# A change to a kernel

A Trainium2 kernel in raw Bass. Each change is traced through the code before it is run; then its result is given, and at the end why.

## The inputs

From the reference program:

~~~python
kernel_name = 'mk_flamingo_gated_d2_seqx_r8_786ae6'
~~~

The reference program's inputs, by name, type and shape:

~~~text
x: float32 [16, 56, 128]
ctx_1024: float32 [16, 1500, 128]
mask_BxS2_ff1: float32 [16, 1500]
mask_BxS2_if1: int32 [16, 1500]
g_xattn: float32 [2]
g_ffn: float32 [2]
L0_xattn_wq: float32 [128, 128]
L0_xattn_wk: float32 [128, 128]
L0_xattn_wv: float32 [128, 128]
L0_xattn_ln_gamma: float32 [128]
L0_xattn_ln_beta: float32 [128]
L0_xattn_dense_w: float32 [128, 128]
L0_xattn_dense_b: float32 [128]
L0_ffn_w_gate: float32 [512, 128]
L0_ffn_w_up: float32 [512, 128]
L0_ffn_w_down: float32 [128, 512]
L1_xattn_W_q: float32 [128, 128]
L1_xattn_b_q: float32 [128]
L1_xattn_W_k: float32 [128, 128]
L1_xattn_b_k: float32 [128]
L1_xattn_W_v: float32 [128, 128]
L1_xattn_b_v: float32 [128]
L1_xattn_W_o: float32 [128, 128]
L1_xattn_b_o: float32 [128]
L1_ffn_gate_w: float32 [8, 128]
L1_ffn_w1: float32 [512, 8, 128]
L1_ffn_b1: float32 [8, 512]
L1_ffn_w2: float32 [128, 8, 512]
L1_ffn_b2: float32 [8, 128]
~~~

## The kernel

This version passes the check below. Parts that the changes do not touch are left out, as marked.

~~~python
from contextlib import ExitStack
import concourse.bass as bass
from concourse import mybir
ALU = mybir.AluOpType
ACT = mybir.ActivationFunctionType
AX = mybir.AxisListType
F32 = mybir.dt.float32
BF16 = mybir.dt.bfloat16
I32 = mybir.dt.int32
B, S, D = 16, 56, 128
S2 = 1500
H, DK = 16, 8
T, TK = 12, 125
GT, NG = 4, 3
NT = B // 2
HALF = 64
ND = B * S // 128
COLS = NT * 128
INNER = 512
FC = INNER // 128
E = 8
HQ = H * S
# ... lines 23 to 25 left out
KCW = S2 // KC
# ... lines 27 to 29 left out
NPAIR = H // 2
SLOTS = 2 * NG
KVW = D + H
# ... lines 33 to 76 left out
    i, par = at
# ... lines 78 to 91 left out
    i, par = at
# ... lines 93 to 113 left out
    i, par = at
# ... lines 115 to 121 left out
def loads(b, par, n=1):
# ... lines 123 to 135 left out
def build(nc, xh, ctxT, m0, m1, gates, rows, bq, bk, wkv0, wq0, dense0, wg0, wu0, wd0, wq1, wk1, wv1, wo1,
          gatew, w1, b1, w2, b2, bv, ident_in, hmask_in, hmask1_in, pmask_in,
          rank_in, out):
    with ExitStack() as ctx:
        def sb(name, shape, dt=F32):
            return ctx.enter_context(nc.sbuf_tensor(name, shape, dt))
        sems = {}
        def sem(name):
            if name not in sems:
                sems[name] = ctx.enter_context(nc.semaphore(name))
            return sems[name]
# ... lines 147 to 150 left out
        xT = sb("xT", [128, COLS])
        qT = sb("qT", [128, COLS])
# ... lines 153 to 159 left out
        hmask = sb("hmask", [128, H])
        hmask1 = sb("hmask1", [128, H])
        pmask = sb("pmask", [128, 2])
        bv_sb = sb("bv_sb", [128, 1])
        bvb = sb("bvb", [128, 128])
        rank = sb("rank", [128, NT, E])
        eps_ln = sb("eps_ln", [128, 1])
        eps_in = sb("eps_in", [128, 1])
        gate_sb = sb("gate_sb", [128, 4])
        th = sb("th", [128, 4])
        row = sb("row", [128, 4, D])
        GAMMA, BETA, DENSE_B, B_O = range(4)
        gmask = sb("gmask", [128, D])
        bmask = sb("bmask", [128, D])
        wkv = sb("wkv", [128, 2, D])
        wkv_mean = sb("wkv_mean", [128, 2])
        wq0_sb = sb("wq0_sb", [128, D])
        dense_sb = sb("dense_sb", [128, D])
        bq_sb = sb("bq_sb", [128, 1])
        bk_sb = sb("bk_sb", [128, 1])
        wq1_sb = sb("wq1_sb", [128, D])
        wk1_sb = sb("wk1_sb", [128, D])
        wv1_sb = sb("wv1_sb", [128, D])
        wo1_sb = sb("wo1_sb", [128, D])
        em = sb("em", [128, B * T])
        em2 = sb("em2", [128, B * T])
        emcat = sb("emcat", [128, B * T, 3])
        mi = sb("mi", [128, B * T], I32)
        keep = sb("keep", [128, B * T])
        kscale = sb("kscale", [128, B * T])
        kbias = sb("kbias", [128, B * T])
        kept = sb("kept", [128, B])
# ... lines 192 to 198 stand in the diff
        arena = sb("arena", [128, 8264])
        KN = arena[:, 0:3072].rearrange("p (s t d) -> p s t d", s=6, t=GT)
        VN = arena[:, 3072:6216].rearrange("p (s t d) -> p s t d", s=6, t=GT)
        SQ = arena[:, 6216:8264].rearrange("p (s n) -> p s n", s=2)
        hT = arena[:, 0:2 * FC * B * S].rearrange("p (s c n) -> p s c n", s=2, c=FC)
        wgu = sb("wgu", [128, 2, INNER])
        wdn = sb("wdn", [128, FC, D])
        wgub = sb("wgub", [128, 2, INNER], BF16)
        wdnb = sb("wdnb", [128, FC, D], BF16)
        wabs = sb("wabs", [128, 3])
        wmean = sb("wmean", [128, 3])
        wscale = sb("wscale", [128, 3])
        xqb = sb("xqb", [128, 2, D], BF16)
        xqT = sb("xqT", [128, 2, 128], BF16)
        wg2 = sb("wg2", [128, 3])
        mhalf = sb("mhalf", [128, 1])
        spare = sb("spare", [128, 1])
        amax = sb("amax", [128, NT])
        qs = sb("qs", [128, NT])
        cg = sb("cg", [128, NT])
        cu = sb("cu", [128, NT])
        cd = sb("cd", [128, NT])
        silu = sb("silu", [128, 2, INNER])
        lin = xn[:, 0:2, :]
        nrm = xn[:, 2:4, :]
        rowsT = xn[:, 4:6, :]
        qrest = xn[:, 6:8, :]
        t0b = t0[:].rearrange("p t d -> p (t d)").bitcast(BF16)
        hqb = t0b[:, 0:2 * INNER].rearrange("p (s n) -> p s n", s=2)
        hqT = t0b[:, 2 * INNER:4 * INNER].rearrange("p (s c n) -> p s c n", s=2, c=FC)
        KP = [[sb(f"KP{n}_{k}", [128, S2], BF16) for k in range(3)] for n in range(2)]
        krest = kvall[:, :, :].rearrange("p b n -> p (b n)")[:, 0:S2]
# ... lines 231 to 236 left out
        Qb = [sb(f"Qb{n}", [128, H, S], BF16) for n in range(2)]
# ... lines 238 to 261 left out
        ps = ctx.enter_context(nc.psum_tensor("ps", [128, 8, 512], F32))
# ... lines 263 to 265 left out
        def nd_place(t):
            return (2, KVW * t) if t < 2 else ((t - 2) // 3, KVW * ((t - 2) % 3))
        mixed = nc.dram_tensor("mixed", (B, H * S, DK), F32, kind="Internal").ap()
# ... lines 269 to 271 left out
        def bc(ap, n, shape):
            return ap.unsqueeze(n).broadcast_to(shape)
        def x_of(n):
            return x[:].rearrange("p t d -> p (t d)")[:, bass.ds(n * D, D)]
        @block.sync
        def _(sp):
# ... lines 278 to 285 left out
            def load_ctx0(b, par, wait):
                if wait:
                    sp.wait_ge(sem("y_ready"), NG * (b - 1))
                sp.dma_start(cT[par][:], ctxT[:, bass.ds(b * S2, S2)]).then_inc(sem(f"ctx0_in{par}"), 16)
# ... lines 290 to 301 left out
            for par in range(2):
                sp.wait_ge(sem("y_ready"), NG * (B - 1 + par))
                sp.dma_start(cT[par][:], ctxT[:, S2 * par:S2 * par + S2]).then_inc(sem(f"ctx1_in{par}"), 16)
            def mix_out(tiles, done):
                for i in tiles:
                    for par in range(2):
                        sp.dma_start(mixed[2 * i + par].rearrange("(h s) e -> s h e", h=H),
                                     att[HALF * par:HALF * par + S, i, :].rearrange("s (h e) -> s h e", h=H)
                                     ).then_inc(sem(done), 16)
            def mix_in(tiles, done):
                for par in range(2):
                    sp.dma_start(att[HALF * par:HALF * par + S, tiles, :],
# ... lines 314 to 323 left out
            def load_ctx1(at):
                w, par = 2 * at[0] + at[1], at[1]
                sp.wait_ge(sem("side_ready"), filled(prev(at), "V2"))
                sp.dma_start(cT[par][:], ctxT[:, bass.ds((w + 2) * S2, S2)]).then_inc(sem(f"ctx1_in{par}"), 16)
# ... lines 328 to 351 left out
            def experts(i):
                for par in range(2):
                    e = 2 * i + par
                    first = isinstance(i, int) and i == 0
                    if not first:
                        sp.wait_ge(sem("h_ready"), 8 * (e - 1))
                    sp.dma_start(w1_sb[par], w1[:, bass.ds(e * INNER, INNER)]).then_inc(sem(f"w1_in{par}"), 16)
                    sp.dma_start(b1_sb[par][:], b1[:, bass.ds(e * FC, FC)]).then_inc(sem(f"b1_in{par}"), 16)
                    if not first:
                        sp.wait_ge(sem("down_ready"), 2 * (e - 1))
                    sp.dma_start(w2_sb[par], w2[:, bass.ds(e * INNER, INNER)]).then_inc(sem(f"w2_in{par}"), 16)
            experts(0)
            for ready, count, src, flat, dst, name in (("e_var", NT, x, x_flat, xd, "xd"),
                                                       ("pg_ready", 1, pg, pg_flat, pgd[:], "pgd")):
                sp.wait_ge(sem(ready), count)
                for par in range(2):
                    sp.dma_start(flat.rearrange("(i two s) d -> two s i d", two=2, s=S)[par],
                                 src[HALF * par:HALF * par + S, :, :]).then_inc(sem(name + "_out"), 16)
# ... lines 370 to 379 left out
        def _(pe):
            def transpose_tiles(src, bank, done):
                for t in range(NT):
                    ins = nc.tensor.transpose(bank4(bank)[:, t, :], src[:, t, :], ident[:])
                    if t % 4 == 3:
                        ins.then_inc(sem(done), 1)
            def project_tiles(lhs, ready, w, bank, done):
                for t in range(NT):
                    if t % 4 == 0:
                        pe.wait_ge(sem(ready), t // 4 + 1)
                    ins = nc.tensor.matmul(bank4(bank)[:, t, :], lhs[:, 128 * t:128 * t + 128], w,
                                           start=True, stop=True)
                ins.then_inc(sem(done), 1)
            pe.wait_ge(sem("x_in"), 32)
            pe.wait_ge(sem("ln_done"), 1)
            transpose_tiles(xn, 0, "xT0_ps")
            pe.wait_ge(sem("setup_in"), 80)
            project_tiles(xT, "xT0_ready", wq0_sb[:], 2, "q0_ps")
            def y_group(b, par, g, first):
                n = NG * b + g
                if g == 0:
                    pe.wait_ge(sem(f"ctx0_in{par}"), loads(b, par))
                if first:
                    if g == 0:
                        pe.wait_ge(sem("wkv_ready"), 1)
                    if g == 2:
                        pe.wait_ge(sem("q0T_ready"), 2)
                else:
                    pe.wait_ge(sem("kn_ready"), n - 2)
                    pe.wait_ge(sem("vn_ready"), n - 2)
                for t in range(GT):
                    c0 = (GT * g + t) * TK
                    ins = nc.tensor.matmul(ps2[0:TK, 1024 * g + 256 * t:1024 * g + 256 * t + 256],
                                           cT[par][:, c0:c0 + TK], wkv[:].rearrange("p k d -> p (k d)"),
                                           start=True, stop=True)
                ins.then_inc(sem("y_ready"), 1)
            def kv_group(b, par, g, first):
# ... lines 417 to 422 stand in the diff
                s6 = NG * par + g
                for t in range(GT):
                    ins = nc.tensor.matmul(ps[:, 6 + par, 0:D + 2], KN[0:TK, s6, t, :], VN[0:TK, s6, t, 0:D + 2],
                                           start=(g == 0 and t == 0), stop=(g == NG - 1 and t == GT - 1))
                ins.then_inc(sem("kv_done"), 1)
            pe.sem_inc(sem("kv_done"), SLOTS)
            y_group(0, 0, 0, True)
            pe.wait_ge(sem("q0_ready"), 1)
            transpose_tiles(t0, 4, "q0T_ps")
            for g in range(1, NG):
                y_group(0, 0, g, True)
            def numerators(batches):
# ... lines 435 to 443 stand in the diff
                for g in range(NG):
                    y_group(2 * i + 1, 1, g, False)
                    kv_group(2 * i, 0, g, first)
                for g in range(NG):
                    if not last:
# ... lines 449 to 455 stand in the diff
                    name, = names(n, earlier)
                    at0 = at if name in units(at) else prev(at)
                    if bank_of(at0, name) != bank:
                        pe.wait_ge(sem(free_of(at0, name)), emptied(at0, name))
                z = slot(n)
                unit = unit.split(".")[0]
                psb = ps[:, bank, :].bitcast(BF16)
                if unit == "AT":
                    pe.wait_ge(sem("mix_in0" if n < 2 else "mix_in1"), 32)
                    return nc.tensor.transpose(ps[:, bank, 0:D], att[:, n, :], ident[:])
                if unit == "DE":
                    has_freed("AT")
                    return nc.tensor.matmul(ps[:, bank, 0:D], rowsT[:, z, :], dense_sb[:], start=True, stop=True)
                if unit == "XT":
                    pe.wait_ge(sem("xq_ready"), n + 1)
                    return nc.tensor.transpose(psb[:, 0:D], xqb[:, z, :], identb[:])
                if unit in "GU":
                    if unit == "G":
                        if fixed(n) and n == 0:
                            pe.wait_ge(sem("wq_ready"), 1)
                        has_freed("XT")
                    return nc.tensor.matmul(ps[:, bank, :], xqT[:, z, :], wgub[:, "GU".index(unit), :],
                                            start=True, stop=True)
                if unit == "HT":
                    pe.wait_ge(sem("hq_ready"), n + 1)
                    for c in range(FC):
                        ins = nc.tensor.transpose(psb[:, 128 * c:128 * c + 128], hqb[:, z, 128 * c:128 * c + 128],
                                                  identb[:])
                    return ins
                if unit == "DN":
# ... lines 486 to 488 left out
                    for c in range(FC):
                        ins = nc.tensor.matmul(ps[:, bank, 0:D], hqT[:, z, c, :], wdnb[:, c, :],
                                               start=(c == 0), stop=(c == FC - 1))
                    return ins
                if unit == "LT":
                    pe.wait_ge(sem("xn_ready"), n + 1)
                    return nc.tensor.transpose(ps[:, bank, 0:D], nrm[:, z, :], ident[:])
                has_freed("LT")
                return nc.tensor.matmul(ps[:, bank, 0:D], wq1_sb[:], rowsT[:, z, :], start=True, stop=True)
            def fill(at, unit, b, par):
                bank = bank_of(at, unit)
# ... lines 500 to 502 left out
                if unit[0] == "K":
# ... lines 504 to 508 left out
                    ins = nc.tensor.matmul(ps[:, bank, 0:KCW], wk1_sb[:], cT[par][:, KCW * k:KCW * k + KCW],
                                           start=True, stop=True)
                elif unit[0] == "V":
                    g = int(unit[1])
                    for t in range(GT):
                        c0 = (GT * g + t) * TK
                        ins = nc.tensor.matmul(ps[0:TK, bank, 128 * t:128 * t + 128], cT[par][:, c0:c0 + TK],
                                               wv1_sb[:], start=True, stop=True)
                elif unit[:2] == "MX":
# ... lines 518 to 522 left out
                    ins = nc.tensor.matmul(ps[:, bank, 0:KCW], q[:, 128 * c:128 * c + 128],
                                           KP[par][0][:, KCW * k:KCW * k + KCW], start=True, stop=True)
                elif unit.split(".")[0] in CHAIN:
                    ins = chain(at, unit, b, bank)
                elif unit == "SH":
                    pe.wait_ge(sem("mneg_ready"), b + 1)
                    for c in range(CH):
                        for k in range(2):
                            lo, hi = max(128 * c, HQ2 * k), min(128 * c + 128, HQ2 * k + HQ2)
                            if lo < hi:
                                r = ONES + 32 * k
                                ins = nc.tensor.matmul(ps[r:r + 1, bank, lo - HQ2 * k:hi - HQ2 * k],
                                                       mneg[:, c:c + 1], identb[:, lo - 128 * c:hi - 128 * c],
                                                       start=True, stop=True)
                elif unit == "OT":
                    pe.wait_ge(sem("o_ready"), b + 1)
                    wanted = ident[:].rearrange("p (q n) -> p q n", q=4)
                    for c in range(2):
                        for k in range(2):
                            lhs, at0 = O[:, PAIRW * c + S * k:PAIRW * c + S * k + S], OTW * (2 * c + k) + DK * (1 - k)
                            lo = (DK + 1) * k
                            ins = nc.tensor.matmul(ps[HALF * par:HALF * par + S, bank, at0:at0 + 4 * (DK + 1)],
                                                   lhs, wanted[:, :, lo:lo + DK + 1], start=True, stop=True)
                elif unit == "FT":
                    pe.wait_ge(sem("an_ready"), 2 * b + 2)
                    ins = nc.tensor.transpose(ps[:, bank, 0:D], an[:], ident[:])
                elif unit == "FO":
                    ins = nc.tensor.matmul(ps[:, bank, 0:D], anT[:], wo1_sb[:], start=True, stop=True)
                else:
                    pe.wait_ge(sem("xe_ready"), b + 1)
                    ins = nc.tensor.transpose(ps[:, bank, 0:D], xe[:], ident[:])
# ... lines 554 to 560 stand in the diff
            pe.wait_ge(sem("kept_ready"), 1)
            nc.tensor.matmul(ps[:, 7, 0:B], onesf[0:TK, :], kept[0:TK, :], start=True, stop=True)
            nc.tensor.matmul(ps[:, 7, 128:128 + D], bvb[:], wo1_sb[:], start=True, stop=True,
                             skip_group_check=True).then_inc(sem("kept_ps"), 1)
            def both(*of):
                for u in of:
                    for n in range(2):
                        fill(BEFORE, f"{u}.{n}", n, 0)
            fill(BEFORE, "K2", 0, 0)
            pe.wait_ge(sem("att0_ready"), 2)
            both("AT", "DE")
            for unit in ("V0", "V1"):
                fill(BEFORE, unit, 0, 0)
            both("XT", "G", "U")
            fill(BEFORE, "V2", 0, 0)
            both("HT", "DN")
            for n in range(2):
                fill(BEFORE, f"LT.{n}", n, 0)
                fill(BEFORE, f"Q1.{n}", n, 0)
            def scores(at, t, k, first):
                b, par = 2 * at[0] + at[1], at[1]
                n = b * T + t
                if t == 0 and k == 0:
                    pe.wait_ge(sem(f"stacked{par}"), loads(b, par, 2 * STACK))
                    pe.wait_ge(sem(free_of(prev(at), "SH")), emptied(prev(at), "SH"))
                if k == 0 and not (first and t < 2):
                    pe.wait_ge(sem("p_ready"), n - 1)
                for p in range(4 * k, 4 * k + 4):
                    c0 = S2 * p + TK * t
                    ins = nc.tensor.matmul(ps[:, 2 * (t % 2) + k, PAIRW * (p % 4):PAIRW * (p % 4) + PAIRW],
                                           KS[par][:, c0:c0 + 128], QS[par][:, PAIRW * p:PAIRW * p + PAIRW],
# ... lines 592 to 594 left out
            def weigh(b, par, t, first):
                n = b * T + t
                pe.wait_ge(sem("p_ready"), n + 1)
                if t == 0 and not (first and par == 0):
                    pe.wait_ge(sem("o_ready"), b)
                for p in range(NPAIR):
                    r, c = PW * (p % 4), PAIRW * (p // 4)
                    ins = nc.tensor.matmul(ps[r:r + PW, 7, c:c + PAIRW], Vp[par][0:TK, t, p, :],
                                           P[t % 2][0:TK, PAIRW * p:PAIRW * p + PAIRW],
                                           start=(t == 0 and p < 4), stop=(t == T - 1), skip_group_check=True)
                ins.then_inc(sem("pv_done"), 1)
            def window(at, first_pair):
# ... lines 607 to 614 left out
                first = first_pair and par == 0
                for t in range(T):
                    scores(at, t, 0, first)
                    units_at(t, 0)
                    scores(at, t, 1, first)
# ... lines 620 to 622 left out
                    elif not first:
# ... lines 624 to 640 left out
            for t in range(NT):
                ins = nc.tensor.matmul(ps[:, 6, E * t:E * t + E], xT[:, 128 * t:128 * t + 128], gw_sb[:],
                                       start=True, stop=True)
            ins.then_inc(sem("logit_ps"), 1)
            def up(e, par, first):
                pe.wait_ge(sem(f"w1_in{par}"), loads(e, par))
                xv = xT[:].rearrange("p (b q) -> p b q", q=HALF)
                for c in range(FC):
                    for k in range(2):
                        u = 2 * c + k
                        if not (first and u < 4):
# ... lines 652 to 654 left out
            def down(e, par, first):
                pe.wait_ge(sem(f"w2_in{par}"), loads(e, par))
                pe.wait_ge(sem("h_ready"), 8 * e + 8)
                for k in range(2):
                    if not first:
                        pe.wait_ge(sem("moe_done"), 2 * e + k - 3)
                    for t in range(min(4, ND - 4 * k)):
                        for c in range(FC):
                            lhs = hT[:, par, c, 512 * k + 128 * t:512 * k + 128 * t + 128]
                            ins = nc.tensor.matmul(ps[:, 4 + 2 * par + k, 128 * t:128 * t + 128], lhs,
                                                   w2_sb[par][:, c, :], start=(c == 0), stop=(c == FC - 1),
                                                   skip_group_check=True)
# ... lines 667 to 678 left out
            def pair2(i):
                fixed = isinstance(i, int)
                first, last = fixed and i == 0, fixed and i == E // 2 - 1
                up(2 * i + 1, 1, False)
                if first:
                    second_biases()
                down(2 * i, 0, first)
                if not last:
                    up(2 * i + 2, 0, False)
                if first:
                    pe.wait_ge(sem("b2_done"), 1)
                down(2 * i + 1, 1, first)
            in_pairs(pe, pair2, E // 2)
        @block.scalar
        def _(act):
            def ln_std(n, eps):
                act.wait_ge(sem("ln_var"), n)
                nc.scalar.activation(sd[:], mv[:, :, 1], ACT.Sqrt, bias=eps[:]).then_inc(sem("ln_std"), 1)
            def copy_halves(dst, bank, done, ready):
                for k in range(2):
                    act.wait_ge(sem(done), k + 1)
                    nc.scalar.copy(dst[:, 512 * k:512 * k + 512], ps[:, bank + k, :]).then_inc(sem(ready), 1)
            def fill_ones(n, lo, hi):
                nc.scalar.copy(KSF[n][:, lo:hi], two_ones[:].broadcast_to([128, hi - lo])).then_inc(sem(f"ks{n}_ready"), 1)
            act.wait_ge(sem("setup_done"), 1)
            fill_ones(0, 0, KSW // 2 + 1)
            ln_std(1, eps_ln)
            copy_halves(xT, 0, "xT0_ps", "xT0_ready")
            ln_std(2, eps_in)
            copy_halves(qT, 4, "q0T_ps", "q0T_ready")
            def square(b, par, g, first_pair):
                n, k = NG * b + g, NG * par + g
                act.wait_ge(sem("y_ready"), n + 1)
                if not (first_pair and k < 2):
                    act.wait_ge(sem("ss_ready"), n - 1)
                nc.scalar.activation(SQ[0:TK, k % 2, :], ps2[0:TK, 1024 * g:1024 * g + 1024], ACT.Square,
                                     scale=float(D) ** -0.5).then_inc(sem("sq_ready"), 1)
            def deviation(n, k):
                act.wait_ge(sem("ss_ready"), n + 1)
                nc.scalar.activation(sdk[0:TK, k % 2, :], ss[0:TK, k % 2, :], ACT.Sqrt,
                                     bias=eps_in[0:TK, :]).then_inc(sem("sdk_ready"), 1)
            def values(n, k):
                act.wait_ge(sem("kn_ready"), n + 1)
                act.wait_ge(sem("emc_ready"), n + 1)
                for t in range(GT):
                    c0 = 1024 * (k % NG) + 256 * t + D
# ... lines 725 to 730 stand in the diff
                    for g in range(NG):
# ... lines 732 to 742 stand in the diff
                g = int(unit[1])
                act.wait_ge(sem("side_ready"), filled(at, unit))
                if g == 0 and not (fixed(b) and b < 2):
                    act.wait_ge(sem("pv_done"), T * (b - 1))
                nc.scalar.copy(Vp[par][0:TK, GT * g:GT * g + GT, :, 1:1 + 2 * DK],
                               ps[0:TK, bank_of(at, unit), :].rearrange("p (t j d) -> p t j d", t=GT, j=NPAIR)
                               ).then_inc(sem("side_free"), 1)
            def key_part1(at, unit, b, par):
                k = int(unit[1])
                act.wait_ge(sem("side_ready"), filled(at, unit))
                if k == 0 and not (fixed(b) and b == 0):
                    act.wait_ge(sem("kp3_ready"), b)
                cols = slice(KCW * k, KCW * k + KCW)
                nc.scalar.activation(krest[:, cols], ps[:, bank_of(at, unit), 0:KCW],
                                     ACT.Identity, bias=bk_sb[:]).then_inc(sem("side_free"), 1)
                act.wait_ge(sem("side_free"), emptied(at, unit))
                nc.scalar.copy(KP[par][0][:, cols], krest[:, cols]).then_inc(sem("kp1_ready"), 1)
            def key_part2(b, par):
                act.wait_ge(sem("rest_ready"), KC * (b + 1))
                nc.scalar.copy(KP[par][1][:], krest).then_inc(sem("kp2_ready"), 1)
            def chain(at, unit, n):
                bank, free = bank_of(at, unit), sem(free_of(at, unit))
                act.wait_ge(sem(kind(unit) + "_ready"), filled(at, unit))
                z = slot(n)
                unit = unit.split(".")[0]
                psb = ps[:, bank, :].bitcast(BF16)
                if unit in ("AT", "LT"):
                    nc.scalar.copy(rowsT[:, z, :], ps[:, bank, 0:D]).then_inc(free, 1)
                elif unit == "XT":
                    nc.scalar.copy(xqT[:, z, :], psb[:, 0:D]).then_inc(free, 1)
                elif unit == "G":
                    act.wait_ge(sem("cg_ready"), n + 1)
                    nc.scalar.activation(silu[:, z, :], ps[:, bank, :], ACT.Tanh,
                                         scale=cg[:, z:z + 1]).then_inc(sem("tanh_ready"), 1)
                elif unit == "HT":
                    nc.scalar.copy(hqT[:, z, :, :].rearrange("p c n -> p (c n)"), psb[:, 0:INNER]).then_inc(free, 1)
                elif unit == "Q1":
                    if not (fixed(n) and n < 2):
                        act.wait_ge(sem("q_ready"), 2 * n)
                    nc.scalar.activation(QP[0][:, z, :], ps[:, bank, 0:D], ACT.Identity,
# ... lines 783 to 791 left out
            act.wait_ge(sem("nd_ready"), 2)
# ... lines 793 to 805 left out
            def exponentials(b, par, t, first):
                n = b * T + t
                act.wait_ge(sem("sc_ready"), n + 1)
                if not (first and t < 2):
# ... lines 810 to 812 left out
                nc.scalar.activation(P[t % 2][0:TK, :].rearrange("p (k n) -> p k n", k=2), src, ACT.Exp,
                                     scale=kscale[0:TK, bass.ds(n, 1)],
                                     bias=kbias[0:TK, bass.ds(n, 1)]).then_inc(sem("p_ready"), 1)
            def take_sums(at, b):
# ... lines 817 to 819 left out
                nc.scalar.copy(O[:], ps[:, 7, 0:2 * PAIRW]).then_inc(sem("o_ready"), 1)
            def mixed_rows(at):
                act.wait_ge(sem("side_ready"), filled(at, "FT"))
                nc.scalar.copy(anT[:], ps[:, 6, 0:D]).then_inc(sem("side_free"), 1)
            def normed_rows(at, n):
                act.wait_ge(sem("side_ready"), filled(at, "ET"))
                nc.scalar.copy(seen[:], eps_ln[:])
                nc.scalar.copy(xT[:, bass.ds(n * D, D)], ps[:, 6, 0:D]).then_inc(sem("side_free"), 1)
# ... lines 828 to 874 left out
        def _(pool):
# ... lines 876 to 885 left out
            def keys(b, par, g, first):
                n, k = NG * b + g, NG * par + g
                pool.wait_ge(sem("kv_done"), n + 1)
                pool.wait_ge(sem("rk_ready"), n + 1)
                nc.gpsimd.tensor_tensor(VN[0:TK, k, :, D:D + 3], emcat[0:TK, bass.ds(b * T + GT * g, GT), :],
# ... lines 891 to 893 left out
                nc.gpsimd.tensor_tensor(kn, kn, bc(row[0:TK, GAMMA, :], 1, [TK, GT, D]),
                                        ALU.mult).then_inc(sem("kg_ready"), 1)
                pool.wait_ge(sem("kg_ready"), n + 1)
                nc.gpsimd.tensor_tensor(kn, kn, bc(row[0:TK, BETA, :], 1, [TK, GT, D]),
                                        ALU.add).then_inc(sem("kb0_ready"), 1)
            def pair(i):
                for par in range(2):
                    for g in range(NG):
# ... lines 902 to 913 left out
            def masked(par, n):
                z = slot(n)
                nc.gpsimd.tensor_tensor(Qb[par][:], bc(QP[0][:, z, HALF * par:HALF * par + S], 1, [128, H, S]),
                                        bc(hmask1[:], 2, [128, H, S]), ALU.mult).then_inc(sem("qb_ready"), 1)
            def queries(b, par, n, at):
# ... lines 919 to 925 left out
                for k in range(3):
                    ins = nc.gpsimd.tensor_tensor(QD[par][k][:], bc(QP[k][:, z, HALF * par:HALF * par + S], 1,
                                                                    [128, 2, S]),
                                                  bc(pmask[:], 2, [128, 2, S]), ALU.mult)
                ins.then_inc(sem("q_ready"), 1)
            def deviation(n, j):
                z = slot(n)
                pool.wait_ge(sem("c_var"), turn(n, j, 3))
                nc.gpsimd.tensor_tensor(sd[:, z:z + 1], mv[:, z, 1:2], (eps_ln if j else eps_in)[:], ALU.add).then_inc(sem("eps_added"), 1)
                pool.wait_ge(sem("eps_added"), turn(n, j, 3))
                nc.gpsimd.tensor_tensor(rstd[:, z:z + 1], sd[:, z:z + 1], mhalf[:], ALU.pow).then_inc(sem("rstd_ready"), 1)
            def biased(n):
                nc.gpsimd.tensor_tensor(x_of(n), x_of(n), bmask[:], ALU.add).then_inc(sem("bo_added"), 1)
            def last_deviation(n):
                pool.wait_ge(sem("e_var"), n + 1)
                nc.gpsimd.tensor_tensor(sd[:, 2:3], mv[:, 2, 1:2], eps_ln[:], ALU.add).then_inc(sem("e_added"), 1)
# ... lines 942 to 959 left out
            def pair1(i):
                chained = not (fixed(i) and i >= CHAIN_PAIRS)
                first = fixed(i) and i == 0
# ... lines 963 to 966 left out
                if not first:
# ... lines 968 to 972 left out
                if not first:
# ... lines 974 to 986 left out
        def _(dve):
            v = nc.vector
            steps = [0]
            def step(ins):
                steps[0] += 1
                ins.then_inc(sem("dve_step"), 1)
                dve.wait_ge(sem("dve_step"), steps[0])
            def layernorm(n, src, dst, signal=None):
                for t in range(NT):
                    ins = v.bn_stats(stats[:, t, :], src[:, t, :])
                step(ins)
# ... lines 998 to 1001 left out
                step(v.reciprocal(rstd[:], sd[:]))
                for t in range(NT):
                    ins = v.tensor_scalar(dst[:, t, :], src[:, t, :], mv[:, t, 0:1], rstd[:, t:t + 1],
                                          ALU.subtract, ALU.mult)
                if signal:
                    ins.then_inc(sem(signal), 1)
                else:
                    step(ins)
            def rows_of(k):
                return bc(row[:, k, :], 1, [128, NT, D])
            v.memset(onesf[:], 1.0)
            v.memset(eps_ln[:], EPS_LN)
            v.memset(eps_in[:], EPS_IN)
            v.memset(mhalf[:], -0.5)
            v.memset(two_ones[:], TWO_ONES)
            v.memset(an[:], 0.0)
            v.memset(att[:], 0.0).then_inc(sem("setup_done"), 1)
            dve.wait_ge(sem("x_in"), 32)
            layernorm(1, x, xn, "ln_done")
            step(v.tensor_copy(identb[:], ident[:]))
            dve.wait_ge(sem("wkv_in"), 16)
            step(v.tensor_reduce(wkv_mean[:], wkv[:], AX.X, ALU.add, negate=True))
            step(v.tensor_scalar(wkv_mean[:], wkv_mean[:], 1.0 / D, None, ALU.mult))
            for k in range(2):
                ins = v.tensor_scalar(wkv[:, k, :], wkv[:, k, :], wkv_mean[:, k:k + 1], None, ALU.add)
            ins.then_inc(sem("wkv_ready"), 1)
            dve.wait_ge(sem("setup_in"), 80)
            step(v.tensor_tensor(em2[0:TK, :], em[0:TK, :], em[0:TK, :], ALU.mult))
            v.tensor_copy(emcat[0:TK, :, 0], em2[0:TK, :])
            v.tensor_copy(emcat[0:TK, :, 2], em2[0:TK, :])
            v.memset(rk[:], 1.0)
            v.tensor_copy(emcat[0:TK, :, 1], em[0:TK, :]).then_inc(sem("em_ready"), 1)
# ... lines 1034 to 1040 stand in the diff
            step(v.tensor_tensor(t0[:], t0[:], rows_of(GAMMA), ALU.mult))
            step(v.tensor_tensor(t0[:], t0[:], rows_of(BETA), ALU.add))
            v.tensor_scalar(t0[:], t0[:], 0.0, EPS_IN, ALU.max, ALU.add).then_inc(sem("q0_ready"), 1)
            def norms(n, k):
                dve.wait_ge(sem("sq_ready"), n + 1)
                v.tensor_reduce(ss[0:TK, k % 2, :], SQ[0:TK, k % 2, :].rearrange("p (j d) -> p j d", d=D),
                                AX.X, ALU.add).then_inc(sem("ss_ready"), 1)
            def keys(b, n, k, first_pair):
                g = k % NG
                dve.wait_ge(sem("sdk_ready"), n + 1)
                if not (first_pair and k < 2):
                    dve.wait_ge(sem("emc_ready"), n - 1)
                r = rk[0:TK, k % 2, :, :]
                v.reciprocal(r[:, :, 0:4:3], sdk[0:TK, k % 2, :].rearrange("p (t j) -> p t j", j=2)
                             ).then_inc(sem("rk_ready"), 1)
                dve.wait_ge(sem("rk_ready"), n + 1)
                dve.wait_ge(sem("kv_done"), n + 1)
                y = ps2[0:TK, 1024 * g:1024 * g + 1024].rearrange("p (t n) -> p t n", t=GT)[:, :, 0:D]
                v.tensor_tensor(KN[0:TK, k, :, :], y, bc(r[:, :, 0], 2, [TK, GT, D]),
                                ALU.mult).then_inc(sem("kn_ready"), 1)
            def relu(n, k):
                dve.wait_ge(sem("kb0_ready"), n + 1)
                kn = KN[0:TK, k, :, :]
# ... lines 1064 to 1076 stand in the diff
                    b = 2 * i + par
                    for g in range(NG):
                        n, k = NG * b + g, NG * par + g
                        norms(n, k)
                        if not (first and k < 2):
                            relu(n - 2, (k - 2) % SLOTS)
                        if g == 0 and not first:
                            state(b - 2, par)
                        keys(b, n, k, first)
            in_pairs(dve, pair, B // 2)
            last = NG * B - 1
            relu(last - 1, SLOTS - 2)
            state(B - 2, 0)
            relu(last, SLOTS - 1)
            def nd(t):
                bank, c = nd_place(t)
                return ps[:, bank, c:c + KVW]
            def normalise(tiles):
                for t in tiles:
                    ins = v.tensor_scalar(xn[:, t, 0:H], nd(t)[:, D:KVW], EPS_IN, None, ALU.add)
                step(ins)
                lo, hi = tiles[0], tiles[-1] + 1
                step(v.reciprocal(xn[:, lo:hi, H:2 * H], xn[:, lo:hi, 0:H]))
                for t in tiles:
                    ins = v.tensor_tensor(att[:, t, :].rearrange("p (h d) -> p h d", h=H),
                                          nd(t)[:, 0:D].rearrange("p (h d) -> p h d", h=H),
                                          bc(xn[:, t, H:2 * H], 2, [128, H, DK]), ALU.mult)
                ins.then_inc(sem("att0_ready"), 1)
            dve.wait_ge(sem("nd_ready"), 1)
            normalise(range(0, 2))
            state(B - 1, 1)
            def add_beta(lo, hi):
                step(v.tensor_tensor(x[:, lo:hi, :], x[:, lo:hi, :], bc(bmask[:], 1, [128, hi - lo, D]), ALU.add))
            dve.wait_ge(sem("late_in"), LATE)
            v.tensor_scalar(bvb[:], onesf[:], bv_sb[:], None, ALU.mult)
            v.tensor_reduce(wabs[:, 0:2], wgu[:], AX.X, ALU.add, apply_absolute_value=True)
            v.tensor_reduce(wabs[:, 2:3], wdn[:].rearrange("p c n -> p (c n)"), AX.X, ALU.add,
                            apply_absolute_value=True).then_inc(sem("wabs_ready"), 1)
            step(v.tensor_scalar(keep[0:TK, :], mi[0:TK, :], 0.0, None, ALU.not_equal))
# ... lines 1116 to 1118 left out
            v.tensor_scalar(gmask[:], row[:, GAMMA, :], th[:, 0:1], None, ALU.mult)
            step(v.tensor_scalar(bmask[:], row[:, BETA, :], th[:, 0:1], None, ALU.mult))
            add_beta(0, 2)
            dve.wait_ge(sem("nd_ready"), 2)
# ... lines 1123 to 1126 left out
            step(v.tensor_scalar(wmean[:], ps[:, 3, 0:3], 1.0 / (INNER * D), 1e-5, ALU.mult, ALU.max))
            step(v.reciprocal(wscale[:], wmean[:]))
            v.tensor_scalar(wg2[:, 0:1], wmean[:, 0:1], 0.5, None, ALU.mult)
            v.tensor_scalar(wg2[:, 2:3], wmean[:, 2:3], th[:, 2:3], None, ALU.mult)
            for k in range(2):
                ins = v.tensor_scalar(wgu[:, k, :], wgu[:, k, :], wscale[:, k:k + 1], ROUND, ALU.mult, ALU.add)
            step(ins)
            v.tensor_scalar(wg2[:, 1:2], wg2[:, 0:1], wmean[:, 1:2], None, ALU.mult)
            step(v.tensor_scalar(wgu[:], wgu[:], ROUND, -1.0, ALU.subtract, ALU.max))
            v.tensor_scalar(wgub[:], wgu[:], 1.0, None, ALU.min).then_inc(sem("wq_ready"), 1)
            def masks():
                v.tensor_scalar(kscale[0:TK, :], keep[0:TK, :], SCALE, None, ALU.mult)
                step(v.tensor_scalar(keep[0:TK, :], keep[0:TK, :], 1.0, None, ALU.subtract))
                v.tensor_tensor(kbias[0:TK, :].rearrange("p (b t) -> p b t", b=B),
                                keep[0:TK, :].rearrange("p (b t) -> p b t", b=B),
                                bc(anykept[0:TK, :], 2, [TK, B, T]), ALU.mult).then_inc(sem("kb_ready"), 1)
            def down_weights():
                step(v.tensor_scalar(wdn[:], wdn[:], wscale[:, 2:3], ROUND, ALU.mult, ALU.add))
                step(v.tensor_scalar(wdn[:], wdn[:], ROUND, -1.0, ALU.subtract, ALU.max))
                v.tensor_scalar(wdnb[:], wdn[:], 1.0, None, ALU.min).then_inc(sem("wd_ready"), 1)
            def output_bias():
                step(v.tensor_tensor(bmask[:], ps[:, 7, 128:128 + D], row[:, B_O, :], ALU.add))
                v.tensor_scalar(bmask[:], bmask[:], th[:, 1:2], None, ALU.mult).then_inc(sem("bo_ready"), 1)
# ... lines 1150 to 1157 left out
            def key_rest(b, par, k):
                dve.wait_ge(sem("kp1_ready"), KC * b + (k + 1))
                cols = slice(KCW * k, KCW * k + KCW)
                v.tensor_tensor(krest[:, cols], krest[:, cols], KP[par][0][:, cols],
# ... lines 1162 to 1168 left out
            def dense(at, n):
# ... lines 1170 to 1172 left out
                v.tensor_tensor(lin[:, z, :], src, row[:, DENSE_B, :], ALU.add).then_inc(free, 1)
                closed(at, name)
                statistics(n, 0, lin[:, z, :])
            def first_sum(n):
                z = slot(n)
                dve.wait_ge(sem("c_var"), turn(n, 0, 3))
                v.scalar_tensor_tensor(lin[:, z, :], lin[:, z, :], mv[:, z, 0:1], gmask[:], ALU.subtract,
# ... lines 1180 to 1182 left out
                v.scalar_tensor_tensor(x_of(n), lin[:, z, :], rstd[:, z:z + 1], x_of(n), ALU.mult,
                                       ALU.add).then_inc(sem("x1_ready"), 1)
# ... lines 1185 to 1203 left out
            def quantised(n):
                z = slot(n)
                dve.wait_ge(sem("qs_ready"), turn(n, 0, 2))
                v.tensor_scalar(lin[:, z, :], nrm[:, z, :], qs[:, z:z + 1], ROUND, ALU.mult,
                                ALU.add).then_inc(sem("round_ready"), 1)
# ... lines 1209 to 1214 left out
            def gate(at, n):
# ... lines 1216 to 1219 left out
                v.scalar_tensor_tensor(silu[:, z, :], silu[:, z, :], 1.0, src, ALU.add, ALU.mult).then_inc(free, 1)
# ... lines 1221 to 1232 left out
            def hidden_quantised(n):
                z = slot(n)
                dve.wait_ge(sem("qs_ready"), turn(n, 1, 2))
                v.tensor_scalar(silu[:, z, :], silu[:, z, :], qs[:, z:z + 1], ROUND, ALU.mult,
                                ALU.add).then_inc(sem("round_ready"), 1)
# ... lines 1238 to 1241 left out
            def second_sum(at, n):
# ... lines 1243 to 1246 left out
                v.scalar_tensor_tensor(x_of(n), src, cd[:, z:z + 1], x_of(n), ALU.mult, ALU.add).then_inc(free, 1)
# ... lines 1248 to 1255 left out
            def query_parts(at, n):
# ... lines 1257 to 1260 left out
                v.scalar_tensor_tensor(qrest[:, z, :], src, bq_sb[:], QP[0][:, z, :], ALU.add,
# ... lines 1262 to 1291 left out
            def empty(at, unit, b, par):
                bank = bank_of(at, unit)
                dve.wait_ge(sem("aux_ready"), filled(at, unit))
                if unit[:2] == "MX":
# ... lines 1296 to 1298 left out
                    ins = v.tensor_reduce(mx[:, c, k:k + 1], ps[:, bank, 0:KCW], AX.X, ALU.max)
                elif unit == "SH":
                    if not (fixed(b) and b < 2):
                        dve.wait_ge(sem("sc_ready"), T * (b - 1))
                    for k in range(2):
                        r = ONES + 32 * k
                        ins = v.tensor_copy(QS[par][ONES:ONES + 1, HQ2 * k:HQ2 * k + HQ2],
                                            ps[r:r + 1, bank, 0:HQ2])
                ins.then_inc(sem(free_of(at, unit)), 1)
            def heads(at, b, par):
                bank, r = bank_of(at, "OT"), slice(HALF * par, HALF * par + S)
                dve.wait_ge(sem("side_ready"), filled(at, "OT"))
                four = ps[r, bank, 0:4 * OTW].rearrange("p (g n) -> p g n", g=4)
# ... lines 1312 to 1318 left out
                for k in range(2):
                    lo = (DK + 1) * (1 - k)
                    src = four[:, k::2, lo:lo + 4 * (DK + 1)].rearrange("p c (q n) -> p c q n", q=4)[:, :, :, 0:DK]
                    ins = v.tensor_tensor(dst[:, k], src, bc(rd[:, k], 3, [S, 2, 4, DK]), ALU.mult)
# ... lines 1323 to 1325 left out
            def last_sum(at, n):
                dve.wait_ge(sem("bo_added"), n + 1)
                dve.wait_ge(sem("side_ready"), filled(at, "FO"))
                v.scalar_tensor_tensor(x_of(n), ps[:, 6, 0:D], th[:, 1:2], x_of(n), ALU.mult,
                                       ALU.add).then_inc(sem("side_free"), 1)
# ... lines 1331 to 1424 left out
            step(v.tensor_reduce(pm[:], lg, AX.X, ALU.max))
            v.tensor_tensor(pr[:], lg, bc(pm[:], 2, full3), ALU.subtract).then_inc(sem("logit_ready"), 1)
            dve.wait_ge(sem("pexp_ready"), 1)
            step(v.tensor_reduce(pd[:], pr[:], AX.X, ALU.add))
            step(v.reciprocal(pd[:], pd[:]))
            step(v.tensor_tensor(pr[:], pr[:], bc(pd[:], 2, full3), ALU.mult))
            step(v.tensor_copy(pc[:], pr[:]))
            for k in range(2):
                step(v.tensor_reduce(pm[:], pc[:], AX.X, ALU.max))
                step(v.tensor_tensor(ph[:], pc[:], bc(pm[:], 2, full3), ALU.is_equal))
                step(v.tensor_tensor(ph[:], ph[:], rank[:], ALU.mult))
                step(v.tensor_reduce(pm[:], ph[:], AX.X, ALU.max))
                step(v.tensor_tensor(ph[:], rank[:], bc(pm[:], 2, full3), ALU.is_equal))
                if k == 0:
                    step(v.tensor_copy(pg[:], ph[:]))
                    step(v.scalar_tensor_tensor(pc[:], ph[:], -2.0, pc[:], ALU.mult, ALU.add))
            step(v.tensor_tensor(pg[:], pg[:], ph[:], ALU.add))
            step(v.tensor_tensor(pg[:], pg[:], pr[:], ALU.mult))
# ... lines 1443 to 1448 left out
            v.tensor_tensor(xd, xd, bank4(6)[:, 0:ND, :], ALU.add).then_inc(sem("b2_done"), 1)
            def add_expert(e, par, first_pair):
                for k in range(2):
# ... lines 1452 to 1456 left out
                    for t in range(min(4, ND - 4 * k)):
                        ins = v.scalar_tensor_tensor(xd[:, 4 * k + t, :], ps[:, 4 + 2 * par + k, 128 * t:128 * t + 128],
                                                     pgd[:, 4 * k + t, bass.ds(e, 1)], xd[:, 4 * k + t, :],
                                                     ALU.mult, ALU.add)
# ... lines 1461 to 1465 left out
def _layout(v):
# ... lines 1467 to 1471 left out
    xh[HALF:HALF + S] = x4[:, 1].transpose(1, 0, 2)
# ... lines 1473 to 1479 left out
    return {
# ... lines 1481 to 1506 left out
        "hmask_in": np.repeat(np.eye(H, dtype=f), DK, axis=0),
        "hmask1_in": np.repeat(np.eye(H, dtype=f), DK, axis=0)[order],
        "pmask_in": np.repeat(np.eye(2, dtype=f), HALF, axis=0),
# ... lines 1510 to 1523 left out
~~~

## The check

Each version is built for the chip and then run in the instruction-level simulator with its race detector on. The run must end, and the outputs must be finite and agree with the reference within bounds. A version can fail by a data race, a semaphore race, a deadlock, NaN or inf, wrong values, a read of memory that it has not written, or a refusal by the build. The simulator fills memory that was never written with NaN and refuses most reads of bytes that still belong to an earlier tile. The race detector takes semaphore waits and drains, with what follows from them, as order. Queue order serves between TensorE's matmuls and transposes, except in the row-tile case below; on another engine it does not order a compute instruction's write after an earlier compute instruction's read, whatever the distance. It also counts as data races, when nothing orders them, two engines on one PSUM bank and 32-partition quadrant, reads included; two matmuls from different row tiles of one tiling mode into one bank and quadrant; and two Pool instructions in which different Q7 cores both read or both write the same 16 partitions, the cores being counted from each operand's start partition. A wait on an engine's compute instruction covers its earlier compute instructions. Most reads of SBUF or PSUM bytes last written under another tensor's name are refused, padding included.

## Change 1, to the kernel above

~~~diff
--- before.py
+++ after.py
@@ -192,7 +192,9 @@
         anykept = sb("anykept", [128, B])
         cT = [sb(f"cT{n}", [128, S2]) for n in range(2)]
         kvall = sb("kvall", [128, B, KVW])
-        kvtmp = sb("kvtmp", [128, 2, D])
+        hbeta = sb("hbeta", [128, D])
+        ks2 = sb("ks2", [128, 2])
+        qk = xT
         ss = sb("ss", [128, 2, 2 * GT])
         sdk = sb("sdk", [128, 2, 2 * GT])
         rk = sb("rk", [128, 2, GT, 4])
@@ -417,6 +419,7 @@
                 n = NG * b + g
                 if g == 0 and not first:
                     pe.wait_ge(sem("kv_read"), b - 1)
+                    pe.wait_ge(sem("ks2_ready"), b - 1)
                 pe.wait_ge(sem("kp_ready"), n + 1)
                 pe.wait_ge(sem("vn_ready"), n + 1)
                 pe.wait_ge(sem("emc_ready"), n + 1)
@@ -435,9 +438,12 @@
                 for b in batches:
                     t, r = b // 2, HALF * (b % 2)
                     bank, c = nd_place(t)
-                    ins = nc.tensor.matmul(ps[r:r + HALF, bank, c:c + KVW],
-                                           qT[:, HALF * b:HALF * b + HALF], kvall[:, b, :], start=True, stop=True)
-                ins.then_inc(sem("nd_ready"), 1)
+                    nc.tensor.matmul(ps[r:r + HALF, bank, c:c + KVW],
+                                     qT[:, HALF * b:HALF * b + HALF], kvall[:, b, :], start=True, stop=True)
+                    ins = nc.tensor.matmul(ps[r:r + HALF, bank, c:c + D],
+                                           qk[:, HALF * b:HALF * b + HALF], hbeta[:], start=False, stop=True,
+                                           skip_group_check=True)
+                return ins
             def pair(i):
                 first = isinstance(i, int) and i == 0
                 last = isinstance(i, int) and i == B // 2 - 1
@@ -449,7 +455,9 @@
                         y_group(2 * i + 2, 0, g, False)
                     kv_group(2 * i + 1, 1, g, first)
                     if last and g == 1:
-                        numerators(range(0, 4))
+                        pe.wait_ge(sem("qk_ready"), 8)
+                        numerators(range(0, 4)).then_inc(sem("nd_ready"), 1)
+                        numerators(range(4, 8))
             in_pairs(pe, pair, B // 2)
             def chain(at, unit, n, bank):
                 def has_freed(earlier):
@@ -554,7 +562,8 @@
                 ins.then_inc(sem(kind(unit) + "_ready"), 1)
             pe.wait_ge(sem("kv_read"), B)
             fill(BEFORE, "K0", 0, 0)
-            numerators(range(4, B))
+            pe.wait_ge(sem("qk_ready"), B)
+            numerators(range(8, B)).then_inc(sem("nd_ready"), 1)
             fill(BEFORE, "K1", 0, 0)
             pe.wait_ge(sem("wabs_ready"), 1)
             nc.tensor.matmul(ps[:, 3, 0:3], onesf[:], wabs[:], start=True, stop=True).then_inc(sem("wsum_ps"), 1)
@@ -725,6 +734,15 @@
                     ins = nc.scalar.activation(VN[0:TK, k, t, 0:D], ps2[0:TK, c0:c0 + D], ACT.Copy,
                                                scale=VN[0:TK, k, t, D + 2:D + 3])
                 ins.then_inc(sem("vn_ready"), 1)
+            def key_sums(b, par):
+                act.wait_ge(sem("kv_done"), NG * (b + 1) + SLOTS)
+                nc.scalar.copy(ks2[:, par:par + 1], ps[:, 6 + par, D:D + 1]).then_inc(sem("ks2_ready"), 1)
+            def beta_queries(b, par):
+                act.wait_ge(sem("ks2_ready"), b + 1)
+                cols = bass.ds(HALF * b, HALF)
+                nc.scalar.activation(qk[:, cols], qT[:, cols], ACT.Copy,
+                                     scale=ks2[:, par:par + 1]).then_inc(sem("qk_ready"), 1)
+            act.wait_ge(sem("q0T_ready"), 2)
             def pair(i):
                 first = isinstance(i, int) and i == 0
                 for par in range(2):
@@ -732,11 +750,19 @@
                         k = NG * par + g
                         n = NG * (2 * i + par) + g
                         square(2 * i + par, par, g, first)
+                        if g == 0 and not first:
+                            key_sums(2 * i + par - 2, par)
+                        if g == 1 and not first:
+                            beta_queries(2 * i + par - 2, par)
                         if not (first and k < 1):
                             values(n - 1, (k - 1) % SLOTS)
                         deviation(n, k)
             in_pairs(act, pair, B // 2)
+            key_sums(B - 2, 0)
             values(NG * B - 1, SLOTS - 1)
+            beta_queries(B - 2, 0)
+            key_sums(B - 1, 1)
+            beta_queries(B - 1, 1)
             act.wait_ge(sem("setup_in"), 80)
             nc.scalar.activation(th[:], gate_sb[:], ACT.Tanh).then_inc(sem("th_ready"), 1)
             def values1(at, unit, b, par):
@@ -1034,7 +1060,7 @@
             hm3 = bc(hmask[:], 2, [128, H, DK])
             v.tensor_tensor(gmask[:].rearrange("p (h d) -> p h d", h=H),
                             row[:, GAMMA, :].rearrange("p (h d) -> p h d", h=H), hm3, ALU.mult)
-            step(v.tensor_tensor(bmask[:].rearrange("p (h d) -> p h d", h=H),
+            step(v.tensor_tensor(hbeta[:].rearrange("p (h d) -> p h d", h=H),
                                  row[:, BETA, :].rearrange("p (h d) -> p h d", h=H), hm3, ALU.mult))
             dve.wait_ge(sem("q0_ps"), 1)
             layernorm(2, bank4(2), t0)
@@ -1064,13 +1090,11 @@
                 v.tensor_scalar(kn, kn, 0.0, EPS_IN, ALU.max, ALU.add).then_inc(sem("kp_ready"), 1)
             def state(b, par):
                 dve.wait_ge(sem("kv_done"), NG * (b + 1) + SLOTS)
+                dve.wait_ge(sem("ks2_ready"), b + 1)
                 kv = ps[:, 6 + par, :]
-                v.tensor_tensor(kvtmp[:, par, :], kv[:, 0:D], gmask[:], ALU.mult).then_inc(sem("kvt_ready"), 1)
+                v.tensor_tensor(kvall[:, bass.ds(b, 1), 0:D], kv[:, 0:D].unsqueeze(1), gmask[:].unsqueeze(1), ALU.mult)
                 v.tensor_tensor(kvall[:, bass.ds(b, 1), D:KVW], hmask[:].unsqueeze(1),
-                                bc(kv[:, D + 1:D + 2], 1, [128, 1, H]), ALU.mult)
-                dve.wait_ge(sem("kvt_ready"), b + 1)
-                v.scalar_tensor_tensor(kvall[:, bass.ds(b, 1), 0:D], bmask[:].unsqueeze(1), kv[:, D:D + 1],
-                                       kvtmp[:, par, :].unsqueeze(1), ALU.mult, ALU.add).then_inc(sem("kv_read"), 1)
+                                bc(kv[:, D + 1:D + 2], 1, [128, 1, H]), ALU.mult).then_inc(sem("kv_read"), 1)
             def pair(i):
                 first = isinstance(i, int) and i == 0
                 for par in range(2):
~~~

### Trace

1. Hunks in order.
 - Buffers: `kvtmp` (1024 B per partition) goes. `hbeta` (512 B) and `ks2` (8 B) come. `qk` is another handle on `xT`.
 - `kv_group`: adds a wait on `ks2_ready >= b-1`.
 - `numerators`: a second matmul per batch with `start=False`; it returns `ins`.
 - Last pair, g==1: waits for `qk_ready >= 8`, then runs batches 0-3 with `nd_ready` and 4-7 without.
 - Tail: waits for `qk_ready >= 16`, then batches 8-15 with `nd_ready`.
 - ACT: adds `key_sums`, `beta_queries`, a wait on `q0T_ready`, and their calls.
 - DVE: the head-masked beta goes to `hbeta`. `state` drops `kvtmp` and `kvt_ready` and waits on `ks2_ready`.

2. Algebra. Before, kvall[d',d] = kv·gmask + bmask[d',d]·kv[d',D], contracted with qT. Now qT.T @ (kv·gmask) is added to (qT·ks2).T @ hbeta, where ks2[d'] = kv[d',D] is a per-partition scale. The sum is the same, and columns D:KVW come only from the first matmul. Batch b uses columns 64b..64b+63 of both `qT` and `qk`. The values agree.

3. Does the second matmul add or overwrite? The first has `start=True` on 64 partitions (two quadrants) and columns c:c+144, so it clears the bank's bits there and sets them on its own columns. The very next TensorE instruction writes c:c+128 on the same partitions, where the bits are set. The Trainium skill's PSUM page says such a matmul accumulates. Batch 2 (t=1, bank 2, column 144, r=0) clears bits that batch 0 left, not its data, and batch 0's pair is already complete. Both matmuls contract over 128 rows, so no row tiles differ, and queue order serves. `skip_group_check=True` stands on the second.

4. Are the banks free in the last pair? Batches 0-3 have t=0,1: bank 2. Batches 4-7 have t=2,3: bank 0, columns 0 and 144. Batches 8-15 use bank 0 column 288 and bank 1. y group 45 held banks 0-1, 46 held banks 2-3, and 47 holds 4-5. `kv_group(15,1,0)` waited for `kp_ready`, `vn_ready` >= 46, and `kv_group(15,1,1)` for >= 47. Each `kp_ready` follows `kn_ready`, and each `vn_ready` follows that group's square on ACT. Both readers of banks 0-3 are done. After `nd_ready` 1 DVE reads bank 2 while PE writes bank 0: separate banks.

5. Is kvall written for batches 4-7 by then? `kv_group(15,1,0)` waits for `kv_read >= 14`, which covers states 0..13. `kv_read` moved to the second instruction of `state`, and a wait on it covers the earlier one.

6. `krest` aliases kvall columns 0:1500. If KCW is 500 (KC is left out), K0's part covers 0:500, batches 0-3. K0 is still issued after those reads, as before. For the later parts, PE issues the K1 and K2 fills after the last matmul of batches 8-15, later on PE than batches 4-7, and `key_part1` waits for `side_ready`.

7. Is `xT` free when ACT writes `qk`? PE reads it in `project_tiles`, which gives `q0_ps`. DVE waits for that before `q0_ready`, PE waits before `q0T_ps`, and ACT waits for `q0T_ps` in `copy_halves`. The new `act.wait_ge(sem("q0T_ready"), 2)` also orders ACT's own writes of qT and xT. Later writes such as `normed_rows` follow the ACT wait for `nd_ready` 2. Any alias of xT in omitted lines is not visible.

8. ks2 on one engine. Write then read: `beta_queries` waits for `ks2_ready >= b+1`. Read then overwrite: `beta_queries(0,0)` sits at batch 2, g=1, and `key_sums(2,0)` at batch 4, g=0. Queue order does not help on ACT. Between them, `deviation(7)` after the read gives `sdk_ready` 8, DVE `keys(7)` waits for it and gives `kn_ready` 8, and ACT `values(7)` waits for that. Tightest tail: `beta_queries(13,1)` is in iteration 46, `deviation(46)` follows, and `values(46)` in iteration 47 waits for `kn_ready` 47. `key_sums(15,1)` comes after. Ordered.

9. Bank 6+par conflict between ACT and DVE? `state` waits for `ks2_ready >= b+1`, so the ACT read is complete. PE's next `start` there waits for `kv_read` and `ks2_ready >= b-1`. `key_sums(b)` follows `kv_done` of batch b, whose matmuls followed `kv_read` of batch b-2. The K0 fill waits for `kv_read` 16, which implies `ks2_ready` 16.

10. Removed `kvt_ready` wait. Which orders went with it? The rk rewrite in `keys(n)` comes after `keys(n-2)` read it: `sdk_ready` n+1 follows `values(n-1)`, which waits for `kn_ready` n. KN slots are held by `kv_done` n+1. ss is rewritten after `sq_ready` n+1, whose square follows `deviation(n-2)`. gmask is rewritten in the tail after `state(15,1)` read it: `step(... keep ...)` waits between them. All stand without `kvt_ready`.

11. First definitions. hbeta is written inside `step` before `q0_ready`, so PE sees it. bmask is no longer set early; its only printed early reader was `state`, and later `step(v.tensor_scalar(bmask[:], row[:, BETA, :], ...))` writes it whole before `add_beta`.

12. Deadlock? At batch b, g=0, ACT does `square`, then waits for `kv_done` 3(b-1)+6. PE issues `kv_group(b-2,·,2)` before `y_group(b,·,0)`, which that square already needed. For b=2: kv n=2 needs `relu(2)`, done at DVE iteration 4, and `values(2)` at ACT iteration 3. Neither depends on iteration 6. For b=15, the count 48 is met likewise.
 Tail: `key_sums(14)` waits for 51, from `kv_group(14,0,2)`, whose `relu(44)` is in iteration 46. Then `values(47)` needs `kn_ready` 48, from the DVE loop. DVE `state(14)` gets `ks2_ready` 15, then runs `relu(47)`. PE's wait for `qk_ready` 8 is met long before, since betas 0..13 lie inside the ACT loop. `kv_group(15,1,2)` brings `kv_done` 54, then `key_sums(15)`, `qk_ready` 16 and `ks2_ready` 16. DVE gets `nd_ready` 1, runs `state(15)`, and `kv_read` reaches 16. PE goes on. No cycle.

13. Semaphore counts: `ks2_ready` and `qk_ready` are raised only by ACT in batch order, 14 in the loop and 2 after, 16 each. `nd_ready` still totals 2.

14. Legality: ACT reads PSUM and writes fp32 SBUF. `ACT.Copy` with a pointer scale already stands in `values`. The DVE product has one PSUM input and shapes [128,1,128]. Space shrinks.

15. Weighing: no fault was found on the printed lines. The riskiest new access is the overwrite of ks2[:,1] by `key_sums(15,1)` after `beta_queries(13,1)`, closed by `act.wait_ge(sem("kn_ready"), n + 1)` in `values(46)`. Next is reuse of xT, closed by `act.wait_ge(sem("q0T_ready"), 2)`. The remaining risk is in omitted aliases. The forecast is a pass.

Verdict before the run: it passes the check (chance of passing: 87 in 100).

### Result

The version passed the check. It also gave the right result on a Trainium2 chip.

## Why change 1 passed

A near version failed with a data race:

~~~text
PsumBankConflict: PSUM bank conflict (core 0): DVE READ(ps) and the earlier Activation READ(ps) both use PSUM bank 6, partitions 0-31, and nothing orders them: the earlier instruction is Activation instruction #41 and engine DVE is only synchronized with Activation instructions through #40.
Prior Instruction I-6387 : ACT TensorCopy wait:S[kv_done]>=R[Activation_tmp_6384] out=[dt.float32@ks2_set:[[2, 128], [1, 1]]] in=[dt.float32@ps_set+3200:[[4096, 128], [1, 1]]]  update:S[ks2_ready]++1
[cut]
~~~

From that version to this one:

~~~diff
--- before.py
+++ after.py
@@ -440,5 +440,5 @@
                     bank, c = nd_place(t)
                     nc.tensor.matmul(ps[r:r + HALF, bank, c:c + KVW],
-                                     qT[:, HALF * b:HALF * b + HALF], kvall[:, b, :], start=True, stop=False)
+                                     qT[:, HALF * b:HALF * b + HALF], kvall[:, b, :], start=True, stop=True)
                     ins = nc.tensor.matmul(ps[r:r + HALF, bank, c:c + D],
                                            qk[:, HALF * b:HALF * b + HALF], hbeta[:], start=False, stop=True,
@@ -759,8 +759,9 @@
                         deviation(n, k)
             in_pairs(act, pair, B // 2)
+            key_sums(B - 2, 0)
             values(NG * B - 1, SLOTS - 1)
-            for par in range(2):
-                key_sums(B - 2 + par, par)
-                beta_queries(B - 2 + par, par)
+            beta_queries(B - 2, 0)
+            key_sums(B - 1, 1)
+            beta_queries(B - 1, 1)
             act.wait_ge(sem("setup_in"), 80)
             nc.scalar.activation(th[:], gate_sb[:], ACT.Tanh).then_inc(sem("th_ready"), 1)
@@ -1090,4 +1091,5 @@
             def state(b, par):
                 dve.wait_ge(sem("kv_done"), NG * (b + 1) + SLOTS)
+                dve.wait_ge(sem("ks2_ready"), b + 1)
                 kv = ps[:, 6 + par, :]
                 v.tensor_tensor(kvall[:, bass.ds(b, 1), 0:D], kv[:, 0:D].unsqueeze(1), gmask[:].unsqueeze(1), ALU.mult)
~~~

The place most likely to break is PSUM bank 6 + par, which both engines now read after the same `kv_done` count. ACT reads it with `nc.scalar.copy(ks2[:, par:par + 1], ps[:, 6 + par, D:D + 1])`, and DVE reads it in `state`. The line that orders them is `dve.wait_ge(sem("ks2_ready"), b + 1)`: the ACT copy itself raises `ks2_ready`, so DVE starts only once that read is complete.

The near version lacks only this line among those that bear on the fault. Its message names an ACT `TensorCopy` that updates `ks2_ready`, with its input at `ps_set+3200`. Since 3200 = 6·512 + 128, that is bank 6, column D. DVE was synchronized only through instruction #40, and the copy is #41. The DVE instruction is not printed, but it is likely the first product in `state`.

The deciding rule is that two engines may not use one bank and quadrant unordered, reads included. The message applies it and the check states it. The Trainium skill's PSUM page agrees, reporting a collision for ScalarE read against VectorE read.

The added wait closes no cycle. `key_sums(b-2)` follows `square(3b)`, which DVE's `norms(3b)` has already waited for, and the latest DVE and ACT work that `kv_group` waits for directly before that `kv_done` is, in the loop, `relu(3b-4)` and `values(3b-4)`, both earlier. Step 12 covers the tail.

The trace in hindsight. Step 9 decided it: it asked about the ACT and DVE reads of bank 6+par and closed the question with the `ks2_ready >= b+1` wait. Step 12 showed that this wait cannot deadlock, and its counts 48, 51 and 54 recount correctly. Step 15 named the `ks2` overwrite as riskiest, while the near version broke at the access of step 9. Step 6 rested on a guess (KCW of 500, KC left out). Step 7 left aliases of `xT` in omitted lines open. The pass settles these doubts for the checker, and the right result on the chip adds one correct run there.

To carry over. When a change adds a ScalarE read of a PSUM bank and quadrant that VectorE also reads after the same matmul semaphore, check that semaphore waits or drains, with what follows from them, order one read after the other (here one read waits for a semaphore raised by the other), and that a wait added for this closes no cycle.
